# Extra TensorE matmuls at the end of the attention loop body, into a PSUM scratch bank

A Trainium2 kernel in raw Bass, reviewed for correctness before it was run.

## The reference

~~~python
import numpy as np
import jax
import jax.numpy as jnp
def _softmax(x, axis=-1):
    return jax.nn.softmax(x, axis=axis)
def _gelu(x):
    return jax.nn.gelu(x, approximate=True)
def _silu(x):
    return jax.nn.silu(x)
def _sigmoid(x):
    return jax.nn.sigmoid(x)
def _layernorm(x, axis=-1, eps=1e-05):
    m = jnp.mean(x, axis=axis, keepdims=True)
    v = jnp.var(x, axis=axis, keepdims=True)
    return (x - m) / jnp.sqrt(v + eps)
def _scatter_add(tgt, idx, src, axis=0):
    return tgt.at[idx].add(src)
def _segment_sum(src, seg, n):
    return jax.ops.segment_sum(src, seg, n)
kernel_name = 'mk_vit_tower_cls_d1_tok_img768_r4_b27b77'
def setup_inputs(seed: int=0):
    np.random.seed(seed)
    _w = jnp.asarray
    def _rec_inputs():
        import jax
        import jax.numpy as jnp
        _rk = jax.random.key(seed)
        x = -0.000348323 + 0.999952 * jax.random.normal(jax.random.fold_in(_rk, 1), (64, 3, 224, 224), jnp.float32)
        cls_tok = 0.02 * jax.random.normal(jax.random.fold_in(_rk, 5), (1, 1, 192), jnp.float32)
        return (x, cls_tok)
    x, cls_tok = _rec_inputs()
    def _L0_tok_setup():
        import jax, jax.numpy as jnp
        import numpy as np
        P = 16
        N_EMBD = 192
        key = jax.random.key(seed)
        kx, kw, kb = jax.random.split(key, 3)
        B, C, H, W = (32, 3, 96, 96)
        cpp = C * P * P
        x = jax.random.normal(kx, (B, C, H, W), dtype=jnp.float32)
        bound = 1.0 / np.sqrt(cpp)
        W_proj = jax.random.uniform(kw, (N_EMBD, cpp), minval=-bound, maxval=bound, dtype=jnp.float32)
        b_proj = jax.random.uniform(kb, (N_EMBD,), minval=-bound, maxval=bound, dtype=jnp.float32)
        return {'x': x, 'W_proj': W_proj, 'b_proj': b_proj}
    _L0_tok_all = _L0_tok_setup()
    _L0_tok_in = {k: v for k, v in _L0_tok_all.items() if k in ('W_proj', 'b_proj')}
    del _L0_tok_all
    def _L0_attn_setup():
        import jax, jax.numpy as jnp
        import numpy as np
        B, S, H = (2, 512, 192)
        E, NH, WIN = (4, 12, 64)
        HD = H // NH
        NEG = -1e+30
        def _sliding_mask(seq_len, window):
            i = jnp.arange(seq_len)
            d = i[:, None] - i[None, :]
            return (d >= 0) & (d < window)
        key = jax.random.key(seed)
        ks = jax.random.split(key, 7)
        s = 0.02
        return {'x': jax.random.normal(ks[0], (B, S, H), jnp.float32), 'wq': jax.random.normal(ks[1], (E, H, H), jnp.float32) * s, 'wk': jax.random.normal(ks[2], (E, H, H), jnp.float32) * s, 'wv': jax.random.normal(ks[3], (E, H, H), jnp.float32) * s, 'wo': jax.random.normal(ks[4], (E, H, H), jnp.float32) * s, 'w_gate': jax.random.normal(ks[5], (H, E * H), jnp.float32) * s, 'w_up': jax.random.normal(ks[6], (E, H, H), jnp.float32).reshape(H, E * H) * 0 + jax.random.normal(jax.random.fold_in(key, 7), (H, E * H), jnp.float32) * s}
    _L0_attn_all = _L0_attn_setup()
    _L0_attn_in = {k: v for k, v in _L0_attn_all.items() if k in ('wq', 'wk', 'wv', 'wo', 'w_gate', 'w_up')}
    del _L0_attn_all
    def _L0_ffn_setup():
        import jax, jax.numpy as jnp
        import numpy as np
        B, N, C, H, E = (8, 256, 192, 768, 4)
        key = jax.random.key(seed)
        ks = jax.random.split(key, 8)
        s_in = 1.0 / np.sqrt(C)
        s_h = 1.0 / np.sqrt(H)
        return {'x': jax.random.normal(ks[0], (B, N, C), dtype=jnp.float32), 'gate_w': jax.random.normal(ks[1], (C, E), dtype=jnp.float32) * 0.01, 'gate_b': jnp.zeros((E,), dtype=jnp.float32), 'gate_center': jnp.zeros((E,), dtype=jnp.float32), 'w1': jax.random.uniform(ks[2], (E, C, H), jnp.float32, -s_in, s_in), 'b1': jax.random.uniform(ks[3], (E, H), jnp.float32, -s_in, s_in), 'w2': jax.random.uniform(ks[4], (E, H, C), jnp.float32, -s_h, s_h), 'b2': jax.random.uniform(ks[5], (E, C), jnp.float32, -s_h, s_h)}
    _L0_ffn_all = _L0_ffn_setup()
    _L0_ffn_in = {k: v for k, v in _L0_ffn_all.items() if k in ('gate_w', 'gate_b', 'gate_center', 'w1', 'b1', 'w2', 'b2')}
    del _L0_ffn_all
    return {'x': x, 'cls_tok': cls_tok, 'L0_tok_W_proj': _L0_tok_in['W_proj'], 'L0_tok_b_proj': _L0_tok_in['b_proj'], 'L0_attn_wq': _L0_attn_in['wq'], 'L0_attn_wk': _L0_attn_in['wk'], 'L0_attn_wv': _L0_attn_in['wv'], 'L0_attn_wo': _L0_attn_in['wo'], 'L0_attn_w_gate': _L0_attn_in['w_gate'], 'L0_attn_w_up': _L0_attn_in['w_up'], 'L0_ffn_gate_w': _L0_ffn_in['gate_w'], 'L0_ffn_gate_b': _L0_ffn_in['gate_b'], 'L0_ffn_gate_center': _L0_ffn_in['gate_center'], 'L0_ffn_w1': _L0_ffn_in['w1'], 'L0_ffn_b1': _L0_ffn_in['b1'], 'L0_ffn_w2': _L0_ffn_in['w2'], 'L0_ffn_b2': _L0_ffn_in['b2']}
def reference(x, cls_tok, L0_tok_W_proj, L0_tok_b_proj, L0_attn_wq, L0_attn_wk, L0_attn_wv, L0_attn_wo, L0_attn_w_gate, L0_attn_w_up, L0_ffn_gate_w, L0_ffn_gate_b, L0_ffn_gate_center, L0_ffn_w1, L0_ffn_b1, L0_ffn_w2, L0_ffn_b2):
    import jax
    import jax.numpy as jnp
    def _L0_tok_ref(x, W_proj, b_proj):
        import jax, jax.numpy as jnp
        import numpy as np
        P = 16
        N_EMBD = 192
        B, C, H, W = x.shape
        p = P
        x = x.reshape(B, C, H // p, p, W // p, p).transpose(0, 1, 2, 4, 3, 5)
        x = x.transpose(0, 2, 3, 1, 4, 5).reshape(B, H // p * (W // p), C * p * p)
        return jnp.einsum('bnk,ek->bne', x, W_proj) + b_proj
    def _L0_attn_ref(x, wq, wk, wv, wo, w_gate, w_up):
        import jax, jax.numpy as jnp
        import numpy as np
        B, S, H = (2, 512, 192)
        E, NH, WIN = (4, 12, 64)
        HD = H // NH
        NEG = -1e+30
        def _sliding_mask(seq_len, window):
            i = jnp.arange(seq_len)
            d = i[:, None] - i[None, :]
            return (d >= 0) & (d < window)
        b, s, h = x.shape
        nh, hd = (NH, h // NH)
        mask = _sliding_mask(s, WIN)
        scale = jnp.float32(1.0 / np.sqrt(hd))
        outs = []
        for e in range(wq.shape[0]):
            q = (x @ wq[e].T).reshape(b, s, nh, hd).transpose(0, 2, 1, 3)
            k = (x @ wk[e].T).reshape(b, s, nh, hd).transpose(0, 2, 1, 3)
            v = (x @ wv[e].T).reshape(b, s, nh, hd).transpose(0, 2, 1, 3)
            scores = jnp.einsum('bhqd,bhkd->bhqk', q, k) * scale
            scores = jnp.where(mask, scores, NEG)
            attn = jax.nn.softmax(scores, axis=-1)
            o = jnp.einsum('bhqk,bhkd->bhqd', attn, v)
            o = o.transpose(0, 2, 1, 3).reshape(b, s, h)
            outs.append(o @ wo[e].T)
        fused = jnp.concatenate(outs, axis=-1)
        gate = jax.nn.silu(fused @ w_gate.T)
        value = fused @ w_up.T
        return gate * value
    def _L0_ffn_ref(x, gate_w, gate_b, gate_center, w1, b1, w2, b2):
        import jax, jax.numpy as jnp
        import numpy as np
        B, N, C, H, E = (8, 256, 192, 768, 4)
        b, n, c = x.shape
        scores = jnp.einsum('bnc,ce->bne', x, gate_w) + gate_b
        p_experts = jax.nn.softmax(scores - gate_center, axis=-1)
        expert = jnp.argmax(p_experts, axis=-1).reshape(-1)
        xt = x.reshape(-1, c)
        h = jax.nn.gelu(jnp.einsum('tc,ech->eth', xt, w1) + b1[:, None, :], approximate=False)
        out_all = jnp.einsum('eth,ehc->etc', h, w2) + b2[:, None, :]
        out = jnp.take_along_axis(out_all, expert[None, :, None], axis=0)[0]
        return out.reshape(b, n, c)
    h = _L0_tok_ref(x, L0_tok_W_proj, L0_tok_b_proj)
    h = jnp.concatenate([jnp.broadcast_to(cls_tok, (h.shape[0], 1, h.shape[2])), h], axis=1)
    h = h + _L0_attn_ref(_layernorm(h, axis=-1), L0_attn_wq, L0_attn_wk, L0_attn_wv, L0_attn_wo, L0_attn_w_gate, L0_attn_w_up)
    h = h + _L0_ffn_ref(_layernorm(h, axis=-1), L0_ffn_gate_w, L0_ffn_gate_b, L0_ffn_gate_center, L0_ffn_w1, L0_ffn_b1, L0_ffn_w2, L0_ffn_b2)
    return h
_drawn_inputs = setup_inputs
def setup_inputs(seed=0):
    import zlib
    import numpy as np
    out = dict(_drawn_inputs(seed))
    spreads = {'L0_ffn_gate_b': (0.0, 0.8), 'L0_ffn_gate_center': (0.0, 2.0)}
    factors = {'L0_attn_wq': 8.0,
     'L0_attn_wk': 8.0,
     'L0_attn_wv': 8.0,
     'L0_attn_wo': 8.0,
     'L0_attn_w_gate': 8.0,
     'L0_attn_w_up': 8.0,
     'L0_ffn_gate_w': 8.0,
     'L0_ffn_w1': 8.0,
     'L0_ffn_b1': 64.0,
     'L0_ffn_w2': 8.0,
     'L0_ffn_b2': 64.0}
    for name, (base, spread) in spreads.items():
        noise = np.random.default_rng([zlib.crc32(name.encode()), seed]).standard_normal(out[name].shape)
        drawn = base * np.exp(spread * noise) if base else spread * noise
        out[name] = jnp.asarray(drawn.astype(out[name].dtype))
    for name, factor in factors.items():
        out[name] = (out[name] * factor).astype(out[name].dtype)
    return out
~~~

## The kernel before

This version passed the check below.

Parts that the change does not touch are left out, as marked.

~~~python
from contextlib import ExitStack
import concourse.bass as bass
from concourse import mybir
F32 = mybir.dt.float32
F16 = mybir.dt.float16
U32 = mybir.dt.uint32
I32 = mybir.dt.int32
ALU = mybir.AluOpType
ACT = mybir.ActivationFunctionType
AX_X = mybir.AxisListType.X
IMGS = 64
PAIR = 2
STEPS = IMGS // PAIR
TOK = 197
TP = PAIR * TOK
D = 192
KB = 96
DB = D // KB
PATCH = 768
PKT = PATCH // 128
E = 4
HD = 16
G = E * D // KB
HG = KB // HD
HU = HG // 2
HP = HG // 2
QKP = E * D // 128
OB = E * D // 128
TERMS = ((0, 0), (1, 0), (1, 1), (2, 1), (3, 2), (4, 2), (4, 3), (5, 3))
KS, QS = 3, 2
VW = 2 * HD + 1
WIN = 64
HID = 768
HM = HID // 128
ROWS = (128, TOK - 128)
QW = (0, 128)
EDGE = 4
KW0 = (0, TOK - 128 - EDGE)
KWN = (128, 128 + EDGE)
EDGE_STEP = EDGE
PTN = (HU * 128, HU * (TOK - 128) + EDGE)
PT2 = (HU + 1) * (TOK - 128)
UNITS = G * 8
WSCALE = 256.0
INV = 1.0 / WSCALE
MASKED = 61440.0
MASK_ID = 16384.0
LN_EPS = 1e-5
TOKENS = IMGS * TOK
TS = 384
TK = TS // 128
NT = (TOKENS + E * (TS - 1)) // TS
NI = (TOKENS + TS - 1) // TS
CAP = TOKENS + TS
REC_ROWS = E * CAP + TS
IDC = D + 256
REC = IDC + 4
FAR = 1.0e6
FAR_ID = 1 << 20
TPP = TP + 128 - ROWS[1]
W1N, W2N = 2 * 2 * HID, 2 * HM * D
WREC = W1N + W2N
# ... lines 63 to 69 left out
def vit_layer(nc, x_t, wp, tok_bias, wqkv, wo, wgu, gate_w, gate_bc, w1, b1, w2, b2, ident, mask_id,
              masks, before, ids0, fill, table, out):
    rec_d = nc.dram_tensor("rec_d", (REC_ROWS, REC), F32, kind="Internal").ap()
    wx_d = nc.dram_tensor("wx_d", (E, 128, WREC), F16, kind="Internal").ap()
    bx_d = nc.dram_tensor("bx_d", (E, 2, D), F16, kind="Internal").ap()
    with ExitStack() as ctx:
        def sb(name, shape, dt=F32):
            return ctx.enter_context(nc.sbuf_tensor(name, shape, dt))
        attention = ExitStack()
        def sb1(name, shape, dt=F32):
            return attention.enter_context(nc.sbuf_tensor(name, shape, dt))
        def sem(name):
            return ctx.enter_context(nc.semaphore(name))
# ... lines 83 to 96 left out
        rank_s = sb1("rank_s", [128, E])
        mask_id_s = sb1("mask_id_s", [128, 128], F16)
        masks_s = sb1("masks_s", [128, HU * sum(KWN)], F16)
        x_s = sb1("x_s", [128, 2, PKT, TP], F16)
        h_next = sb1("h_next", [128, 4, D])
# ... lines 102 to 123 left out
        XR, PR = 3, 4
        p_s = sb1("p_s", [128, XR * HU * KWN[1]])
        sig = p_s[:, 0:4 * D].rearrange("p (t d) -> p t d", t=4)
        smin = sb1("smin", [128, XR, HU])
        pt_f = sb1("pt_f", [128, PR * 2 * HU * KWN[1]], F16)
        pt = pt_f[:].rearrange("p (r s n) -> p r s n", r=PR, s=2)
        pt_late = w1_s[:].rearrange("p s b e n -> p (s b e n)")[:, 0:PR * 2 * PT2].rearrange(
# ... lines 131 to 149 left out
        bank = [ctx.enter_context(nc.psum_tensor(f"bank{n}", [128, 512], F32)) for n in range(8)]
# ... lines 151 to 163 left out
        S = {n: sem(n) for n in names}
# ... lines 165 to 189 left out
        D_PASSES = ((0, 0, 0), (0, 0, 1), (1, 0, 0), (0, 1, 2), (1, 1, 2))
        def product(psum, passes):
            for n, (stat, mov) in enumerate(passes):
                mm = nc.tensor.matmul(psum, stat, mov, start=(n == 0), stop=(n == len(passes) - 1))
            return mm
        PATCH_BANK, PATCH_PARTS = 7, 6
        def patch_psum(tt):
            return bank[PATCH_BANK][0:tile_of(tt)[3], D * (tt % 2):D * (tt % 2) + D]
        def patch_part(pe, n):
# ... lines 199 to 205 left out
            for p in range(size * part, size * part + size):
                mm = nc.tensor.matmul(patch_psum(tt), *passes[p], start=(p == 0), stop=(p == len(passes) - 1))
            if part == PATCH_PARTS - 1:
                mm.then_inc(S["patch_mm"], 1)
        def turn(pe, z, ready, b0, done):
            for tt in range(4):
# ... lines 212 to 214 left out
                for blk in range(2):
                    mm = nc.tensor.transpose(bank[b0 + blk][:, c0:c0 + rows],
                                             z[0:rows, tt, 128 * blk:128 * blk + 128], ident_s[0:rows, 0:rows])
            mm.then_inc(S[done], 1)
# ... lines 219 to 319 left out
        with nc.Block() as block:
            @block.sync
            def _(sp):
                sp.dma_start(x_raw, x_t[0]).then_inc(x_in, 16)
                consts = [(ident_s, ident), (mask_id_s, mask_id), (masks_s, masks),
                          (tok_bias_s, tok_bias), (gate_bc_s, gate_bc), (before_s, before),
                          (ids_s, ids0), (taken, fill[:, REC:REC + E]), (fill_s, fill[:, 0:REC]),
# ... lines 327 to 355 left out
                    act.wait_ge(merge_mm, g + 1)
                    nc.scalar.activation(wgu_s[:, 0, g, :], bank[g][:, 0:2 * D], ACT.Copy,
                                         scale=WSCALE).then_inc(split_hi, 1)
                act.wait_ge(x_in, 16)
                nc.scalar.copy(x_s[:, 0], x_raw).then_inc(split_hi, 1)
            @block.vector
            def _(dve):
                for n, (stage, c0, cols, rows, _, target, scale, _) in enumerate(splits):
                    dve.wait_ge(split_hi, n + 1)
                    nc.vector.scalar_tensor_tensor(out=target(1), in0=stage[0:rows, c0:c0 + cols],
                                                   scalar=scale, in1=target(0), op0=ALU.mult,
                                                   op1=ALU.subtract).then_inc(split_lo, 1)
                for g in range(OB):
                    dve.wait_ge(split_hi, len(splits) + g + 1)
                    nc.vector.scalar_tensor_tensor(out=wgu_s[:, 1, g, :], in0=bank[g][:, 0:2 * D],
                                                   scalar=WSCALE, in1=wgu_s[:, 0, g, :], op0=ALU.mult,
                                                   op1=ALU.subtract).then_inc(split_lo, 1)
                dve.wait_ge(split_hi, len(splits) + OB + 1)
                nc.vector.tensor_tensor(x_s[:, 1], x_raw, x_s[:, 0], ALU.subtract).then_inc(split_lo, 1)
                dve.wait_ge(split_lo, 4)
                nc.vector.memset(v[:, :, :, :, 2 * HD:VW], 1.0)
                nc.vector.memset(power[:], -0.5)
                for e in range(E):
                    nc.vector.memset(rank_s[:, e:e + 1], float(E - e))
            @block.tensor
            def _(pe):
                pe.wait_ge(const_in, 16 * 2)
                for g in range(OB):
                    parts = [(m, e, k) for m, (b, e) in enumerate(TERMS) if b == g for k in range(DB)]
                    for n, (m, e, k) in enumerate(parts):
                        mm = nc.tensor.matmul(bank[g][:, 0:2 * D], wo_raw[:, k, m, :], wgu_raw[:, e * DB + k, :],
                                              start=(n == 0), stop=(n == len(parts) - 1))
                    mm.then_inc(merge_mm, 1)
        with nc.Block() as block:
            @block.sync
            def _(sp):
                sp.dma_start(x_raw, x_t[1]).then_inc(x_in, 16)
                sp.wait_ge(wx_out, 16 * (3 * E + 2))
            @block.tensor
            def _(pe):
                for n in range(4 * PATCH_PARTS):
                    patch_part(pe, n)
                turn(pe, z, "z1_ready", 4, "z1t_mm")
            @block.scalar
            def _(act):
                high_of(act, 4, zt1, "z1t_mm", "z1t_hi")
            @block.gpsimd
            def _(pool):
                inverse_std(pool, 0)
            @block.vector
            def _(dve):
                nc.vector.memset(stacks_f[:], 0.0)
                chain = Chain(dve)
                for half in range(2):
                    dve.wait_ge(S["patch_mm"], 2 * half + 2)
                    add_token_bias(half).then_inc(S["embedded"], 1)
                    dve.wait_ge(S["embedded"], half + 1)
                    for img in range(PAIR):
                        moments(chain, h_next, 2 * half + img)
                for tt in range(4):
                    normalise(dve, 0, h_next, z, "z1_ready", tt)
                low_of(dve, 4, zt1, "z1t_hi", "z1t_lo")
                nc.vector.memset(zt2[:], 0.0)
                nc.vector.memset(rec[:], 0.0)
                nc.vector.memset(early[:], FAR)
                nc.vector.memset(v[:, :, 1], 0.0)
                dve.wait_ge(wx_out, 16 * (3 * E + 2))
                nc.vector.memset(pt_late, 0.0)
                nc.vector.memset(edges, 0.0)
        nc.all_engine_barrier(sems_to_clear=per_turn)
        qk = [(kind, j) for j in range(QKP) for kind in ("k", "q")]
        proj = qk[:6] + [("v", n) for n in range(8)] + qk[6:]
        v_first, PB = 6, 6
        AT_Z2, AT_Z2_OUT, AT_LOGITS, AT_CHOOSE, AT_COUNT, AT_PLACE = 6, 6, 10, 10, 18, 18
        def last_use(b):
            return max(n for n in range(len(proj)) if n % PB == b) + 1
        def proj_psum(n):
            kind, j = proj[n]
            if kind == "v":
                return bank[n % PB][:, 0:2 * D]
            return bank[n % PB][:, 0:TP]
        def proj_target(n, part):
            kind, j = proj[n]
            if kind == "v":
                half, img, _, _ = tile_of(j // 2)
                return v[:, img, 2 * half, 24 * (j % 2):24 * (j % 2) + 24, part * HD:part * HD + HD]
            return (kt if kind == "k" else qt)[:, j, part, :]
        def proj_src(n):
            p = proj_psum(n)
            return p.rearrange("p (h d) -> p h d", d=HD) if proj[n][0] == "v" else p
        def proj_scale(n):
            return -INV * HD ** -0.5 if proj[n][0] == "q" else INV
        def projected(g):
            return 2 * HP if place_of(g)[0] == 0 else len(proj)
        def stacks_done(g):
            return 16 * 9 * (g // 3 + 1)
        def last_group_of_queries(e):
            return G // 2 * e + G // 2 - 1
        SR, TR = 3, 3
        T_BANK, O_BANK, OT_BANK, Z1_BANK = SR, SR + TR, 7, 4
        GU_BANKS = [u % SR for u in range(UNITS - SR, UNITS)] + [T_BANK] * (SR == 3)
        def o_bank(rows):
            return bank[O_BANK][0:rows, 0:PAIR * HG * VW].rearrange("p (i h c) -> p i h c", i=PAIR, h=HG)
        def p_slot(u):
            c0 = u % XR * HU * KWN[1]
            return p_s[0:ROWS[unit_of(u)[1]], c0:c0 + HU * KWN[unit_of(u)[1]]]
        def probs(u, hl):
            return pt_late[:, u % PR, hl] if unit_of(u)[1] else pt[:, u % PR, hl, 0:PTN[0]]
        def turned_probs(u):
            return bank[T_BANK + u % TR][:, 0:PTN[unit_of(u)[1]]]
        def edge_of(u):
            return u // 8 * 4 + u % 4
        def split_heads(ap):
            return ap.rearrange("p (h k) -> p h k", h=HU)
        LAG_EDGE, LAG_T, LAG_HI, LAG_LO, LAG_PV = 1, 2, 3, 4, 5
        LAG_OC, LAG_OR = 6, 7
        OT_STEP, OT_GAPS, OT_HI, OT_LO = 41, ((0, 3, 6), (0, 1, 3)), 1, 2
        PATCH_STEP, PATCH_GAP, PATCH_LAG, PATCH_RATE = 0, 2, 1, 2
        GU_STEPS = {64: 0, 69: 1, 70: 2, 74: 3}
        LN_STEPS = (70, 74)
        GU_LATE = 77
        PIPE = UNITS // 2 + OT_STEP + OT_GAPS[1][2] + OT_LO + 1
        def window_at(s, lag):
            u = s - lag
            return u // 4 if 0 <= u < UNITS and u % 4 == 3 else None
        def patch_at(s):
            half = 2 * PATCH_PARTS
            n = PATCH_RATE * (s - PATCH_STEP)
            if 0 <= n < half:
                return range(n, n + PATCH_RATE)
            n -= PATCH_RATE * PATCH_GAP
            return range(n, n + PATCH_RATE) if half <= n < 2 * half else ()
        def turned_at(s):
            e, left = divmod(s - OT_STEP, UNITS // 2)
            return (e, OT_GAPS[e].index(left)) if 0 <= e < 2 and left in OT_GAPS[e] else None
        def ot_bank(e, blk):
            return bank[O_BANK if (e, blk) == (1, 1) else OT_BANK]
        with nc.Fori(0, STEPS, hint_back_edge=True) as i:
            with nc.Block(no_gpsimd_drain=True) as block:
                @block.sync
                def _(sp):
                    def stack_queries(g):
                        sp.wait_ge(S["proj_lo"], projected(g))
                        if g >= QS:
                            sp.wait_ge(S["scores_mm"], 8 * (g - QS + 1))
                        j0, p = place_of(g)
                        for b in range(3):
                            sp.dma_start(qst[32 * b:32 * b + 32, g % QS],
                                         qt[32 * p:32 * p + 32, j0:j0 + HP, (0, 0, 1)[b]]
                                         ).then_inc(S[f"stacked{g % 3}"], 16)
                    def stack_keys(g):
                        sp.wait_ge(S["proj_lo"], projected(g))
                        if g >= KS:
                            sp.wait_ge(S["scores_mm"], 8 * (g - KS + 1))
                        j0, p = place_of(g)
                        for b in range(3):
                            for a in range(2):
                                r0, k0 = 32 * b + HD * a, 32 * p + HD * a
                                sp.dma_start(kst[r0:r0 + HD, g % KS, a:HG:2],
                                             kt[k0:k0 + HD, j0:j0 + HP, (0, 1, 0)[b]]
                                             ).then_inc(S[f"stacked{g % 3}"], 16)
                    stack_queries(0)
                    stack_keys(0)
                    for img in range(PAIR):
                        sp.wait_ge(S["proj_lo"], v_first + 2 * img + 2)
                        for j in range(HU):
                            sp.dma_start(v[EDGE_STEP * j:EDGE_STEP * j + EDGE, img, 1, j::HU],
                                         v[KW0[1]:KW0[1] + EDGE, img, 0, j::HU]).then_inc(S["v_dup"], 16)
                    stack_keys(1)
                    for g in range(1, G):
                        stack_queries(g)
                        if g + 1 < G:
                            stack_keys(g + 1)
                @block.tensor
                def _(pe):
                    for n, (kind, j) in enumerate(proj):
                        if n == AT_Z2:
                            turn(pe, z2, "z2_ready", 6, "z2t_mm")
                        if n == AT_LOGITS:
                            pe.wait_ge(S["z2t_lo"], 2)
                            logits()
                        if n == AT_COUNT:
                            count(pe)
                        if n >= PB:
                            pe.wait_ge(S["proj_lo"], n - PB + 1)
                        if kind == "v":
                            _, _, c0, _ = tile_of(j // 2)
                            c0 += j // 4 * (TOK - 256)
                            w0 = 2 * D * (j % 2)
                            passes = [(zt1[:, zi, c0:c0 + 128], wqkv_s[:, s, 2, blk, w0:w0 + 2 * D])
                                      for s, blk, zi in D_PASSES]
                        else:
                            m = 0 if kind == "q" else 1
                            passes = [(wqkv_s[:, s, m, blk, 128 * j:128 * j + 128], zt1[:, zi, :])
                                      for s, blk, zi in D_PASSES]
                        product(proj_psum(n), passes).then_inc(S["proj_mm"], 1)
                    def scores(u):
                        g, half, hh, img = unit_of(u)
                        q0, rows = TOK * img + QW[half], ROWS[half]
                        k0, kn = TOK * img + KW0[half], KWN[half]
                        if u % 8 == 0:
                            pe.wait_ge(S[f"stacked{g % 3}"], stacks_done(g))
                        if u >= SR:
                            pe.wait_ge(S["p_ready"], u - SR + 1)
                        else:
                            pe.wait_ge(S["proj_lo"], last_use(u))
                        ps = bank[u % SR][0:rows, 0:HU * kn]
                        m0 = half * HU * KWN[0]
                        nc.tensor.matmul(ps, mask_id_s[:, 0:rows], masks_s[:, m0:m0 + HU * kn],
                                         start=True, stop=False)
                        for two, j0, j1 in ((0, 0, 2), (1, 2, 3)) if hh == 0 else ((1, 0, 1), (2, 1, 3)):
                            h0 = HU * hh
                            mm = nc.tensor.matmul(ps[:, j0 * kn:j1 * kn], qst[:, g % QS, two, q0:q0 + rows],
                                                  kst[:, g % KS, h0 + j0:h0 + j1, k0:k0 + kn],
                                                  start=False, stop=(j1 == HU))
                        mm.then_inc(S["scores_mm"], 1)
                    def turn_p(u):
                        _, half, _, _ = unit_of(u)
                        rows, kn = ROWS[half], KWN[half]
                        turned = bank[T_BANK + u % TR]
                        pe.wait_ge(S["p_ready"], u + 1)
                        if u >= TR:
                            pe.wait_ge(S["pt_lo"], u - TR + 1)
                        else:
                            pe.wait_ge(S["proj_lo"], last_use(T_BANK + u))
                        if half:
                            pe.wait_ge(S["edge_ready"], edge_of(u) + 1)
                            nc.tensor.transpose(turned[:, HU * rows:HU * rows + rows], edges[0:rows, u % XR],
                                                ident_s[0:rows, 0:rows])
                        for j in range(HU):
                            k0 = j * kn + kn - 128
                            mm = nc.tensor.transpose(turned[:, j * rows:j * rows + rows],
                                                     p_slot(u)[:, k0:k0 + 128], ident_s[0:rows, 0:rows])
                        mm.then_inc(S["pt_mm"], 1)
                    def times_v(u):
                        g, half, hh, img = unit_of(u)
                        w = u // 4
                        rows = ROWS[half]
                        pe.wait_ge(S["pt_lo"], u + 1)
                        if u == 0:
                            pe.wait_ge(S["lg_read"], 1)
                        if u == 4:
                            pe.wait_ge(S["v_dup"], 16 * PAIR * HU)
                        if u % 4 == 0 and w >= 1:
                            pe.wait_ge(S["o_copied"], w)
                        h0 = HG * g + HU * hh
                        o = o_bank(rows)[:, img, HU * hh:HU * hh + HU, :]
                        if half:
                            nc.tensor.matmul(o, probs(u, 0)[:, HU * rows:PT2], v[:, img, 1, h0:h0 + HU, :],
                                             start=True, stop=False)
                        for j in range(HU):
                            for hl in range(2):
                                mm = nc.tensor.matmul(o[:, j], probs(u, hl)[:, j * rows:j * rows + rows],
                                                      v[:, img, 2 * half, h0 + j, :],
                                                      start=(hl == 0 and not half), stop=(hl == 1 and not half))
                        if half:
                            mm = nc.tensor.matmul(o, probs(u, 1)[:, HU * rows:PT2], v[:, img, 1, h0:h0 + HU, :],
                                                  start=False, stop=True)
                        mm.then_inc(S["pv_mm"], 1)
                    def turn_o(e, blk):
                        pe.wait_ge(S["o_ready"], G * e + G)
                        if 3 * e + blk > 0 and (e, blk) != (1, 1):
                            pe.wait_ge(S["ot_lo"], 3 * e + blk - (e == 1 and blk == 2))
                        if e == 0:
                            pe.wait_ge(S["embedded"], 2)
                        for tt in range(4):
                            _, _, c0, rows = tile_of(tt)
                            mm = nc.tensor.transpose(ot_bank(e, blk)[:, c0:c0 + rows],
                                                     o_e[0:rows, e, tt, 128 * blk:128 * blk + 128],
                                                     ident_s[0:rows, 0:rows])
                        mm.then_inc(S["ot_mm"], 1)
                    def gate_up(tt, b):
                        _, _, c0, rows = tile_of(tt)
                        for s, zi in ((0, 0), (0, 1), (1, 0)):
                            mm = nc.tensor.matmul(bank[GU_BANKS[tt]][0:rows, 0:2 * D], ot[:, b, zi, c0:c0 + rows],
                                                  wgu_s[:, s, b, :], start=(b == 0 and s == zi == 0),
                                                  stop=(b == OB - 1 and s == 1))
                        return mm
                    for s in range(PIPE):
                        if s < UNITS:
                            scores(s)
                        for n in patch_at(s):
                            if n == 0:
                                pe.wait_ge(S["x_lo"], 1)
                                pe.wait_ge(S["pos_read"], 1)
                            patch_part(pe, n)
                        if 0 <= s - LAG_T < UNITS:
                            turn_p(s - LAG_T)
                        if 0 <= s - LAG_PV < UNITS:
                            times_v(s - LAG_PV)
                        if turned_at(s):
                            turn_o(*turned_at(s))
                        tt = GU_STEPS.get(s)
                        if tt is not None:
                            if tt == 0:
                                pe.wait_ge(S["ot_lo"], 3)
                            if tt < SR:
                                pe.wait_ge(S["p_ready"], UNITS - SR + tt + 1)
                            else:
                                pe.wait_ge(S["pt_lo"], UNITS)
                            for b in range(OB // 2):
                                gate_up(tt, b)
                        if s == GU_LATE:
                            pe.wait_ge(S["ot_lo"], 4)
                            for tt in range(4):
                                gate_up(tt, 3)
                    turn(pe, z, "z1_ready", Z1_BANK, "z1t_mm")
                    pe.wait_ge(S["ot_lo"], 5)
                    for tt in range(4):
                        gate_up(tt, 4)
                    pe.wait_ge(S["ot_lo"], 6)
                    for tt in range(4):
                        gate_up(tt, 5).then_inc(S["gu_mm"], 1)
                @block.scalar
                def _(act):
                    for n in range(len(proj)):
                        act.wait_ge(S["proj_mm"], n + 1)
                        nc.scalar.activation(proj_target(n, 0), proj_src(n), ACT.Copy,
                                             scale=proj_scale(n)).then_inc(S["proj_hi"], 1)
                        if n == AT_Z2_OUT:
                            high_of(act, 6, zt2, "z2t_mm", "z2t_hi")
                            act.wait_ge(x_in, 16 * i + 32)
                            nc.scalar.copy(x_s[:, 0], x_raw).then_inc(S["x_hi"], 1)
                    act.wait_ge(S["x_lo"], 1)
                    act.dma_start(x_raw, x_t[(i + 2) % STEPS]).then_inc(x_in, 16)
                    for s in range(PIPE):
                        u = s - LAG_HI
                        if 0 <= u < UNITS:
                            half = unit_of(u)[1]
                            act.wait_ge(S["pt_mm"], u + 1)
                            if u >= PR:
                                act.wait_ge(S["pv_mm"], u - PR + 1)
                            nc.scalar.copy(probs(u, 0)[:, 0:PTN[half]], turned_probs(u)
                                           ).then_inc(S["pt_hi"], 1)
                        if s < UNITS:
                            half = unit_of(s)[1]
                            rows, kn = ROWS[half], KWN[half]
                            act.wait_ge(S["min_ready"], s + 1)
                            if s >= XR:
                                act.wait_ge(S["pt_mm"], s - XR + 1)
                            for j in range(HU):
                                ins = nc.scalar.activation(
                                    p_slot(s)[:, j * kn:j * kn + kn], bank[s % SR][0:rows, j * kn:j * kn + kn],
                                    ACT.Exp, scale=-1.0, bias=smin[0:rows, s % XR, j:j + 1])
                            ins.then_inc(S["p_ready"], 1)
                        if turned_at(s - OT_HI):
                            e, blk = turned_at(s - OT_HI)
                            for g in range(last_group_of_queries(e) - 2, last_group_of_queries(e) + 1):
                                act.wait_ge(S[f"stacked{g % 3}"], stacks_done(g))
                            act.wait_ge(S["ot_mm"], 3 * e + blk + 1)
                            nc.scalar.copy(ot[:, 3 * e + blk, 0, :], ot_bank(e, blk)[:, 0:TP]
                                           ).then_inc(S["ot_hi"], 1)
                    high_of(act, Z1_BANK, zt1, "z1t_mm", "z1t_hi")
                    for tt in range(4):
                        rows = tile_of(tt)[3]
                        act.wait_ge(S["gu_mm"], tt + 1)
                        nc.scalar.activation(sig[0:rows, tt, :], bank[GU_BANKS[tt]][0:rows, 0:D], ACT.Tanh,
                                             scale=0.5 * INV).then_inc(S["sig_ready"], 1)
                @block.gpsimd
                def _(pool):
                    def divide(w):
                        half, g = w % 2, w // 2
                        e, gp, rows = g // 4, g % 4, ROWS[half]
                        o = o_e[0:rows, e, 2 * half:2 * half + 2]
                        mine = o[:, :, KB * gp:KB * gp + KB].rearrange("p t (h d) -> p t h d", d=HD)
                        pool.wait_ge(S["o_copied"], w + 1)
                        nc.gpsimd.tensor_tensor(mine, o_raw[0:rows, w % 2, :, :, 0:HD],
                                                o_raw[0:rows, w % 2, :, :, HD:2 * HD],
                                                ALU.add).then_inc(S["o_summed"], 1)
                        pool.wait_ge(S["o_summed"], w + 1)
                        pool.wait_ge(S["o_rcp_ready"], w + 1)
                        rcp = o_rcp[0:rows, w % 2]
                        nc.gpsimd.tensor_tensor(mine, mine, rcp.broadcast_to([rows, PAIR, HG, HD]),
                                                ALU.mult).then_inc(S["o_ready"], 1)
                    inverse_std(pool, 0)
                    pool.wait_ge(S["x_hi"], 1)
                    nc.gpsimd.tensor_tensor(x_s[:, 1], x_raw, x_s[:, 0], ALU.subtract).then_inc(S["x_lo"], 1)
                    nc.gpsimd.tensor_copy(h_in[:, 0:2], h_next[:, 0:2])
                    nc.gpsimd.tensor_copy(h_in[0:ROWS[1], 2:4], h_next[0:ROWS[1], 2:4]).then_inc(S["h_moved"], 1)
                    scatter(pool)
                    for w in range(2 * G):
                        divide(w)
                    inverse_std(pool, 1)
                @block.vector
                def _(dve):
                    chain = Chain(dve)
                    for n in range(len(proj)):
                        dve.wait_ge(S["proj_hi"], n + 1)
                        nc.vector.scalar_tensor_tensor(out=proj_target(n, 1), in0=proj_src(n),
                                                       scalar=proj_scale(n), in1=proj_target(n, 0),
                                                       op0=ALU.mult, op1=ALU.subtract).then_inc(S["proj_lo"], 1)
                        if n == 0:
                            tail_moments(chain)
                        if n == 2:
                            for tt in range(4):
                                normalise(dve, 0, h, z2, "z2_ready", tt)
                        if n == AT_Z2_OUT:
                            low_of(dve, 6, zt2, "z2t_hi", "z2t_lo")
                        if n == AT_CHOOSE:
                            choose(dve, chain)
                        if n == AT_PLACE:
                            place(dve, chain)
                    for s in range(PIPE):
                        w = window_at(s, LAG_OC)
                        if w is not None:
                            rows = ROWS[w % 2]
                            dve.wait_ge(S["pv_mm"], 4 * w + 4)
                            if w >= 2:
                                dve.wait_ge(S["o_ready"], w - 1)
                            nc.vector.tensor_copy(o_raw[0:rows, w % 2], o_bank(rows)).then_inc(S["o_copied"], 1)
                        if s < UNITS:
                            half = unit_of(s)[1]
                            rows, kn = ROWS[half], KWN[half]
                            ps = split_heads(bank[s % SR][0:rows, 0:HU * kn])
                            least = smin[0:rows, s % XR, :]
                            dve.wait_ge(S["scores_mm"], s + 1)
# ... lines 772 to 780 left out
                        if 0 <= u < UNITS and unit_of(u)[1]:
                            dve.wait_ge(S["p_ready"], u + 1)
                            if u >= XR:
                                dve.wait_ge(S["pt_mm"], u - XR + 1)
                            nc.vector.tensor_copy(edges[0:EDGE, u % XR, 0:HU * EDGE],
                                                  split_heads(p_slot(u)[0:EDGE])[:, :, 0:EDGE]
                                                  ).then_inc(S["edge_ready"], 1)
# ... lines 788 to 830 left out
        with nc.Block() as block:
            @block.sync
            def _(sp):
                sp.wait_ge(wx_out, 16 * (3 * E + 2))
            @block.tensor
            def _(pe):
                turn(pe, z2, "z2_ready", 6, "z2t_mm")
# ... lines 838 to 893 left out
        RS, WS, ZS, YS, GS = 4, 3, 2, 2, 4
# ... lines 895 to 908 left out
        T = {n: sem(f"t_{n}") for n in "unscale_set zt_mm zt_hi zt_lo hid_mm gel_ready ht_hi ht_lo ffn_mm y_ready".split()}
        Z_BANK, H_BANK, HB, F_BANK = 0, 2, 3, 5
# ... lines 911 to 918 left out
        with nc.Block() as block:
            @block.sync
            def _(sp):
# ... lines 922 to 927 left out
                for j in range(NT):
# ... lines 929 to 941 left out
                    sp.dma_start(bx_t[:, w], bx_d[bass.ds(e, 1)].rearrange("o s d -> (o s) d")
                                 ).then_inc(wx_in[w], 16)
            @block.tensor
            def _(pe):
                def turn_tile(j):
# ... lines 947 to 949 left out
                    for blk in range(2):
                        for k in range(TK):
                            c0 = D + 128 * blk
                            mm = nc.tensor.transpose(bank[Z_BANK + blk][:, 128 * k:128 * k + 128],
                                                     rec_t[:, j % RS, k, c0:c0 + 128], ident_s[:])
                    mm.then_inc(T["zt_mm"], 1)
# ... lines 956 to 1051 left out
def layouts(x, cls_tok, L0_tok_W_proj, L0_tok_b_proj, L0_attn_wq, L0_attn_wk, L0_attn_wv, L0_attn_wo,
# ... lines 1053 to 1082 left out
    for half in range(2):
        q = QW[half] + np.arange(128)[:, None]
        k = KW0[half] + np.arange(KWN[half])[None, :]
        m = np.where((q - k >= 0) & (q - k < WIN), 0.0, MASKED)
        masks.append(np.tile(m, (1, HU)))
# ... lines 1088 to 1114 left out
def kernel(**inputs):
# ... lines 1116 to 1120 left out
    args = {n: nc.dram_tensor(f"{n}_dram", a.shape, mybir.dt.from_np(a.dtype), kind="ExternalInput").ap()
            for n, a in arrays.items()}
    out = nc.dram_tensor("out_dram", (STEPS, PAIR, TOK, D), F32, kind="ExternalOutput").ap()
# ... lines 1124 to 1127 left out
~~~

## The change

At the end of every trip TensorE has nothing left to do while ScalarE and VectorE finish the gate and the residual, and its clock gate may fall back to half rate before the next trip's projections. The change adds 20 matmuls after the last `gate_up`, on constants already in SBUF (`mask_id_s` and the first 384 columns of `masks_s`). They write to a bank of the turned-probability ring, which is done by then. No instruction consumes their result, and the next trip's projections overwrite the bank with `start=True`.

~~~diff
--- before.py
+++ after.py
@@ -452,8 +452,9 @@
         def last_group_of_queries(e):
             return G // 2 * e + G // 2 - 1
         SR, TR = 3, 3
         T_BANK, O_BANK, OT_BANK, Z1_BANK = SR, SR + TR, 7, 4
+        BUSY, BUSY_BANK = 20, T_BANK + 1
         GU_BANKS = [u % SR for u in range(UNITS - SR, UNITS)] + [T_BANK] * (SR == 3)
         def o_bank(rows):
             return bank[O_BANK][0:rows, 0:PAIR * HG * VW].rearrange("p (i h c) -> p i h c", i=PAIR, h=HG)
         def p_slot(u):
@@ -665,8 +666,11 @@
                         gate_up(tt, 4)
                     pe.wait_ge(S["ot_lo"], 6)
                     for tt in range(4):
                         gate_up(tt, 5).then_inc(S["gu_mm"], 1)
+                    for n in range(BUSY):
+                        nc.tensor.matmul(bank[BUSY_BANK][:, 0:HU * KWN[0]], mask_id_s[:], masks_s[:, 0:HU * KWN[0]],
+                                         start=True, stop=True)
                 @block.scalar
                 def _(act):
                     for n in range(len(proj)):
                         act.wait_ge(S["proj_mm"], n + 1)
~~~

## The check

The check is the build for the chip, then a run in the instruction-level simulator with its race detector on. The run must end, and the outputs must be finite and agree with the reference within bounds. The ways it can end:

A. it passes
B. a data race: two accesses to the same memory (SBUF, PSUM or DRAM) that nothing orders, a PSUM bank conflict among them
C. a semaphore race: a wait that different increments can meet, or an increment or clear that is not ordered with a wait and can change what the wait sees
D. deadlock or hang: instructions wait on each other for ever, whether the build finds the cycle, the simulator stops, or the run times out
E. NaN or inf turns up in an output or on the way
F. wrong values: finite, but they differ from the reference by more than the check allows
G. a read of memory that was never written or still holds another tile's data, or an access out of bounds
H. the build refuses the kernel: no space, an operand or instruction that the hardware rules do not allow, or a check of the builder such as low-precision accumulation
I. the chip stops the program with an error

## The review, before the run

**Bank numbers.** With `SR, TR = 3, 3`, `T_BANK` is 3, `O_BANK` is 6, `OT_BANK` is 7 and `Z1_BANK` is 4. `BUSY_BANK = T_BANK + 1` is therefore also 4. `GU_BANKS` is [1, 2, 0, 3].

**Operands.** `HU * KWN[0]` is 3 * 128 = 384 fp32 columns, or 1536 bytes, inside one 2 KiB bank. `mask_id_s` is fp16 [128, 128] and `masks_s` is fp16 [128, 780]. `scores` already uses both the same way, they are loaded before the loop, and nothing shown writes them again. Safe.

**Bank 4 as a probability bank.** Its last use there is a `turn_p` among the last three units. PE waits `S["pt_lo"], UNITS` at step 74, before `turn(pe, z, "z1_ready", Z1_BANK, "z1t_mm")`. Safe.

**Bank 4 as the z1 bank.** That `turn` runs after the `PIPE` loop and transposes z into banks 4 and 5, columns 0 to 393. Two engines then read those banks. ScalarE does so in `high_of(act, Z1_BANK, zt1, "z1t_mm", "z1t_hi")`. VectorE does so in the matching `low_of`, which lies in left-out lines; the prologue shows the same pair on bank 4. The new matmuls write bank 4, columns 0 to 383, on all 128 partitions. These are the same bytes.

**What orders those reads before the write.** After the z1 transposes PE waits only `S["ot_lo"], 5` and `S["ot_lo"], 6`. It never waits `z1t_hi` or `z1t_lo`.

The sixth `ot_lo` belongs to turn (e, blk) = (1, 2). PE issues that turn at s = 41 + 32 + 3 = 76, ScalarE copies it at 77 and VectorE subtracts at 78, the last step of `PIPE` = 79. ScalarE's `high_of` follows its whole loop, so it follows `ot_hi` 6. VectorE's `ot_lo` 6 needs `ot_hi` 6 but not `z1t_hi`. The sixth `ot_lo` can thus arrive before ScalarE has started to read bank 4, and before VectorE's `low_of`, which must itself wait for `z1t_hi`.

**Does `gate_up(tt, 5)` help?** It is twelve matmuls of 384 columns, about 1.9 µs warm. ScalarE needs two copies of 394 columns from PSUM, about 0.5 µs each, and VectorE two subtractions of similar length. The reads may well be over by the clock, but no semaphore says so. `gu_mm` goes from PE to ScalarE, the wrong direction. A detector that goes by semaphore order sees an unordered write against reads of one bank. The Trainium skill's PSUM page says that a TensorE write and another engine's read in the same bank and quadrant at once raise an error and spoil the read. If the write came first, `zt1` would take mask products in place of the normalised tokens of the next pair.

**Other banks at that point.** Banks 0 to 3 hold gate and up sums that ScalarE and VectorE still read, and bank 5 holds the other z1 half. The choice of bank matters here, and bank 4 is still in use.

**Next trip.** Projection n = 4 rewrites bank 4 with `start=True` on the same engine, in program order. Stale `has_written` bits do no harm.

**Semaphores.** The new matmuls add no increment and no wait, so no count changes and no cycle forms. The build has nothing to refuse: fp16 operands, fp32 PSUM output, 384 columns.

**Least trusted place.** `BUSY_BANK` equals `Z1_BANK`, with no PE wait on `z1t_lo` before the 20 matmuls. A wait on `S["z1t_lo"]` for both of its increments would close it, at the cost of part of the overlap.

Chances: A 7%, B 86%, C 1%, D 1%, E 1%, F 2%, G 1%, H 1%, I 0%.

Forecast: B.

## The result

The version failed with a data race.

~~~text
PsumBankConflict: PSUM bank conflict (core 0): PE WRITE(bank4) and the earlier Activation READ(bank4) both use PSUM bank 4, partitions 0-31, and nothing orders them: the earlier instruction is Activation instruction #303 and engine PE is only synchronized with Activation instructions through #302. Two engines may not access one 2048-byte PSUM bank within the same 32-partition quadrant at the same time, reads included and whether or not their bytes overlap (here partitions 0-127 on Activation and 0-127 on PE): the bank is one single-ported RAM per partition and the hardware does not arbitrate. On trn2 the NEFF runs to completion and NRT reports TRAINIUM_NC_ERROR_TYPE_PSUM_COLLISION (NRT_EXEC_COMPLETED_WITH_ERR, code 1004), a colliding read can return corrupted data and a colliding Activation or DVE write is mostly dropped; measured for every pairing of a PE write, an Activation read or write and a DVE read or write in one block, clean across quadrants and across banks. Order the two with a semaphore wait, or put them on different banks. (neuron-cc's scheduler fences such pairs, in a pass concourse does not run; Tile serializes the accesses to each PSUM bank.)
Prior Instruction I-2676 : ACT TensorCopy wait:S[z1t_mm]>=1 out=[dt.float16@zt1_set:[[1182, 128], [1, 394]]] in=[dt.float32@bank4_set:[[512, 128], [1, 394]]]  update:S[z1t_hi]++1
Current Instruction I-2059 :  PE Matmult out=[dt.float32@bank4_set:[[512, 128], [1, 384]]] in=[dt.float16@masks_s_set:[[780, 128], [1, 384]], dt.float16@mask_id_s_set:[[128, 128], [1, 128]]] start_tensor_calc=True stop_tensor_calc=True tile_size=(128, 128) tile_position=(0, 0) 
~~~

## The repair

A later version passed the same check. Against the failing version:

~~~diff
--- before.py
+++ after.py
@@ -447,19 +447,19 @@
             return -INV * HD ** -0.5 if proj[n][0] == "q" else INV
         def projected(g):
             return 2 * HP if place_of(g)[0] == 0 else len(proj)
         def stacks_done(g):
             return 16 * 9 * (g // 3 + 1)
         def last_group_of_queries(e):
             return G // 2 * e + G // 2 - 1
         SR, TR = 3, 3
         T_BANK, O_BANK, OT_BANK, Z1_BANK = SR, SR + TR, 7, 4
-        BUSY, BUSY_BANK = 20, T_BANK + 1
+        BUSY, BUSY_BANK = 20, O_BANK
         GU_BANKS = [u % SR for u in range(UNITS - SR, UNITS)] + [T_BANK] * (SR == 3)
         def o_bank(rows):
             return bank[O_BANK][0:rows, 0:PAIR * HG * VW].rearrange("p (i h c) -> p i h c", i=PAIR, h=HG)
         def p_slot(u):
             c0 = u % XR * HU * KWN[1]
             return p_s[0:ROWS[unit_of(u)[1]], c0:c0 + HU * KWN[unit_of(u)[1]]]
         def probs(u, hl):
             return pt_late[:, u % PR, hl] if unit_of(u)[1] else pt[:, u % PR, hl, 0:PTN[0]]
         def turned_probs(u):
~~~

## Why

The fault is the choice of bank. The change sets `BUSY, BUSY_BANK = 20, T_BANK + 1`. With `SR, TR = 3, 3`, `T_BANK` is 3, so `BUSY_BANK` is 4. The line above it sets `Z1_BANK` to 4 as well.

At the end of each trip PE runs in this order:

1. `turn(pe, z, "z1_ready", Z1_BANK, "z1t_mm")` transposes the next pair's normalised tokens into banks 4 and 5, columns 0 to 393.
2. PE waits `S["ot_lo"], 5` and does four `gate_up(tt, 4)`.
3. PE waits `S["ot_lo"], 6` and does four `gate_up(tt, 5)`.
4. The 20 new matmuls write bank 4, columns 0 to 383, all 128 partitions.

The reader of bank 4 in the message is ScalarE's `high_of(act, Z1_BANK, zt1, "z1t_mm", "z1t_hi")`, which follows ScalarE's whole `PIPE` loop. The message shows its copy: 394 columns of `bank4_set` into `zt1_set`, waiting `z1t_mm>=1` and raising `z1t_hi`.

PE's newest knowledge of ScalarE comes through the sixth `ot_lo`. That belongs to `turn_o(1, 2)`, issued at s = 41 + 32 + 3 = 76, whose ScalarE copy comes at s = 77. It is the last copy that ScalarE makes before `high_of`. So PE is ordered after it, but not after the first bank 4 read. This fits the message's "only synchronized with Activation instructions through #302" against a read at #303; the numbers themselves are not counted out here. No PE wait names `z1t_hi` or `z1t_lo` after the turn, and `gu_mm` goes from PE to ScalarE, the wrong direction.

The repair changes one name: `BUSY, BUSY_BANK = 20, O_BANK`, which is bank 6. That cures the conflict, because the last printed uses of bank 6 in the trip lie behind waits that PE already makes:

- VectorE's `nc.vector.tensor_copy(o_raw[0:rows, w % 2], o_bank(rows))` is ordered through `o_copied`, then GpSimd's `o_ready`, then PE's `pe.wait_ge(S["o_ready"], G * e + G)`, which for e = 1 waits for all 16 windows.
- `ot_bank(1, 1)` is also `O_BANK`. It is the fifth turned block (3 * 1 + 1 + 1), so its reads are covered by `pe.wait_ge(S["ot_lo"], 5)`. The VectorE line that raises `ot_lo` lies in left-out code; the passing run agrees that it closes both readers.

In the next trip the first write of bank 6 in the printed code is PE's own `turn(pe, z2, "z2_ready", 6, "z2t_mm")`. It runs in PE program order; its ScalarE reader waits on `z2t_mm`, and VectorE's `low_of` is passed `z2t_hi`. The projections use banks 0 to 5 only.

The count 20, the operands, the 384 columns and the loop are the same in the failing and passing versions, so none of them was at fault.

Keeping bank 4 with a PE wait on the finished `z1t_lo` before the matmuls would also supply an order. That is not run, and it could make PE wait longer. The evidence does not settle whether VectorE's `low_of` read of bank 4 would have been reported next, or whether the matmuls bring the speed they might be meant for.

## On a chip

It could do harm on a chip: the Trainium skill's PSUM page says that a TensorE write at the same time as a ScalarE or VectorE read in one bank and quadrant raises `PSUM_COLLISION` and mostly spoils the read. By the code, a matmul that lands before the read would also put mask products into `zt1`. Whether the two meet depends on timing, and no chip run is shown.

## The review in hindsight

The review named the fault and the letter. The deciding steps were to work out `BUSY_BANK` = `Z1_BANK` = 4, and then to ask which PE wait covers the z1 readers: "After the z1 transposes PE waits only `S["ot_lo"], 5` and `S["ot_lo"], 6`." It placed the sixth `ot_hi` before `high_of` in ScalarE's order and found that the sixth `ot_lo` needs that `ot_hi` but not `z1t_hi`, which fits the boundary in the message. It also declined to count about 1.9 µs of `gate_up` as an order.

One real gap is in the remedy. "Other banks at that point" went through banks 0 to 3 and bank 5 and stopped, so the remedy became a wait "at the cost of part of the overlap". Bank 6 was not examined. `ot_bank` puts block (1, 1) there, and the `ot_lo` 5 wait already printed covers it, so a change of bank costs no wait. That is the repair that passed.

## What to carry to other kernels

When an instruction is added that writes a scratch PSUM bank, list every name, literal and computed index that resolves to that bank number, not only the name from which it was derived. Then find the last access on each other engine and the wait on the writing engine that covers it. A semaphore raised by an earlier instruction of the reader, or work that merely takes longer than the read, does not order that read. Prefer a bank whose contents are no longer needed and whose last accesses already lie behind a wait that the writing engine makes.
